# Two-layer transformer with dense and sparse attention and gated feed-forwards, 32 sequences

A Trainium2 kernel in raw Bass, and a series of changes to it. Each change is traced through the code, then its result is given.

Each of 32 turns loads one sequence of 256 tokens by 128 channels and runs an attention over 16 heads, a gated feed-forward, a second attention that gates three branches, and a second feed-forward. PE does the matmuls and transposes, ACT the exponentials and many PSUM copies, DVE the norms, maxima and softmax scaling, Pool the reciprocal roots, bf16 key splits and rotary sums, and SP the loads and stores. Two `misc` PSUM banks are used in turn for short products, and score and output banks also come in pairs. Each attention's softmax denominator is a product column that comes from a column of ones beside the values. Semaphores count upward across turns through `at(i, name, n)`, and DVE and Pool also wait on their own `dve_step` and `pool_step` where one instruction needs an earlier one's result.

## The inputs

The reference program's inputs, by name, type and shape:

~~~text
L0_attn_a_x: float32 [32, 256, 128]
L0_attn_a_W_attn: float32 [384, 128]
L0_attn_a_b_attn: float32 [384]
L0_attn_a_W_proj: float32 [128, 128]
L0_attn_a_b_proj: float32 [128]
L0_attn_b_w_cq: float32 [128, 96]
L0_attn_b_g_qnorm: float32 [96]
L0_attn_b_w_dq_nope: float32 [96, 512]
L0_attn_b_w_dq_rope: float32 [96, 1024]
L0_attn_b_w_ckv: float32 [128, 32]
L0_attn_b_g_kvnorm: float32 [32]
L0_attn_b_w_dk_nope: float32 [32, 512]
L0_attn_b_w_dv: float32 [32, 512]
L0_attn_b_w_krope: float32 [128, 64]
L0_attn_b_w_imp: float32 [128, 1]
L0_attn_b_w_selk: float32 [128, 1536]
L0_attn_b_w_selv: float32 [128, 512]
L0_attn_b_w_wink: float32 [128, 1536]
L0_attn_b_w_winv: float32 [128, 512]
L0_attn_b_w_gate: float32 [128, 3]
L0_attn_b_w_proj: float32 [512, 128]
L0_ffn_w_gate: int32 [384, 128]
L0_ffn_w_up: int32 [384, 128]
L0_ffn_w_down: int32 [128, 384]
~~~

## The kernel

This version passes the check below. Parts that the changes do not touch are left out, as marked.

~~~python
from contextlib import ExitStack
import numpy as np
import concourse.bass as bass
from concourse import mybir
F32 = mybir.dt.float32
BF16 = mybir.dt.bfloat16
I32 = mybir.dt.int32
ALU = mybir.AluOpType
ACT = mybir.ActivationFunctionType
AX_X = mybir.AxisListType.X
NSEQ, T, C = 32, 256, 128
P = 128
TB = T // P
H = 16
DA = C // H
HID = 384
HC = HID // P
QL, KVL = 96, 32
NOPE, ROPE, VD = 32, 64, 32
DB = NOPE + ROPE
KEEP = 32
G = 4
NG = H // G
PARTS = 6
KA = PARTS * DA
SMALL = QL + KVL + ROPE + 3
KR, GT = QL + KVL, QL + KVL + ROPE
BIG = -1e30
FFN_SCALE = 1.0 / 127.0
LN_EPS, RMS_EPS = 1e-5, 1e-6
MISC = [(f"{name}{k}", engine) for name, n, engine in (
# ... lines 32 to 42 left out
MISC_AT = {name: n for n, (name, _) in enumerate(MISC)}
def misc_emptied(engine, before):
    return sum(e == engine for _, e in MISC[:before])
PER_TURN = dict(
# ... lines 47 to 59 left out
FIRST_STORED = 16
def build(nc, a, out):
    ctx = ExitStack()
    with ctx:
        def sb(name, shape, dt=F32):
            return ctx.enter_context(nc.sbuf_tensor(name, shape, dt))
        def bank(name):
            return ctx.enter_context(nc.psum_tensor(name, [P, 512], F32))
        ident = sb("ident", [P, P])
        ident_h = sb("ident_h", [P, P], BF16)
        mask_q = sb("mask_q", [P, P], BF16)
        mask_k = sb("mask_k", [P, P], BF16)
# ... lines 72 to 76 left out
        mean_of = sb("mean_of", [P, P])
        slots = sb("slots", [P, KEEP])
        cosx = sb("cosx", [P, TB, DB])
        sinx = sb("sinx", [P, TB, ROPE])
# ... lines 81 to 89 left out
        wdown = sb("wdown", [P, HC * C])
        wsmall = sb("wsmall", [P, SMALL])
        wimp = sb("wimp", [P, 1])
        wimp_all = sb("wimp_all", [P, P])
        gcol = sb("gcol", [P, 1])
        wq = sb("wq", [QL, H, DB])
        wkv = sb("wkv", [P, 2, H, NOPE])
        wselk = sb("wselk", [P, H, DB])
        wselv = sb("wselv", [P, H, VD])
        wwink = sb("wwink", [P, H, DB])
        wwinv = sb("wwinv", [P, H, VD])
        wproj = sb("wproj", [P, NG, C])
        spare = sb("spare", [P, 4])
        idle = sb("idle", [P, 4])
        x0 = sb("x0", [P, TB, C])
        x1 = sb("x1", [P, TB, C])
        x2 = sb("x2", [P, TB, C])
        x3 = sb("x3", [P, TB, C])
        y = sb("y", [P, TB, C])
        stats = sb("stats", [P, TB, 6])
        mv = sb("mv", [P, TB, 2])
        var = sb("var", [P, 4])
        rstd = sb("rstd", [P, 4])
# ... lines 113 to 115 left out
        rest_q = sb("rest_q", [P, C])
        rest_k = sb("rest_k", [P, C])
        qstack = sb("qstack", [P, TB, H, PARTS, DA], BF16)
        kstack = sb("kstack", [P, TB, H, PARTS, DA], BF16)
        va = sb("va", [P, TB, H, DA + 1])
        negm = sb("negm", [P, TB, H])
        negm_sel = sb("negm_sel", [P, TB, H])
        shift = sb("shift", [48, 4, T], BF16)
        probs = sb("probs", [P, 2, 3, 512])
        rden = sb("rden", [P, 2, TB, G])
        ya = sb("ya", [P, TB, C])
        yaT = sb("yaT", [P, T])
        th = sb("th", [P, 2, T])
        hmid = sb("hmid", [P, 2, T])
        hT = sb("hT", [P, HC, T])
        small = sb("small", [P, TB, SMALL])
        imp = sb("imp", [P, T])
        work = sb("work", [P, T])
        icol = sb("icol", [P, TB])
        rank = sb("rank", [P, TB])
        keep = sb("keep", [P, TB])
        pos = sb("pos", [P, TB])
        onehot = sb("onehot", [P, TB, KEEP])
        z = sb("z", [P, 3])
        zmax = sb("zmax", [P, 1])
# ... lines 141 to 146 left out
        k1full = sb("k1full", [P, TB, H, DB])
        ksfull = sb("ksfull", [KEEP, H, DB])
        swapped = sb("swapped", [P, 2, G, ROPE])
        kr = sb("kr", [P, TB, ROPE])
# ... lines 151 to 155 left out
        kTa = k1T[0:KA, :, :].bitcast(BF16)[:, :, T:2 * T]
        ksT = sb("ksT", [DB, H, KEEP])
        xselT = sb("xselT", [P, KEEP])
        v1 = sb("v1", [P, TB, H, VD + 1])
        vw = sb("vw", [P, TB, H, VD + 1])
        vsel = sb("vsel", [P, NG, G, VD + 1])
        part = k1full[:, :, :, :].rearrange("p n h d -> p (n h d)")\
            .rearrange("p (a n h d) -> p a n h d", a=3, n=TB, h=H)
# ... lines 164 to 168 left out
        s = {name: ctx.enter_context(nc.semaphore(f"s_{name}"))
             for name in (*PER_TURN, "c_loaded", "w_turned", "w_copied", "set_dve", "set_pool")}
        def at(i, name, n):
            return s[name], i * PER_TURN[name] + n + (FIRST_STORED if name == "stored" else 0)
        def halves(ap):
            return ap.bitcast(BF16)[:, 1::2]
        USES = [
# ... lines 176 to 179 left out
        SEL = len(USES)
        GROUPS = [(u, g) for u in range(SEL + 1) for g in range(NG)]
        def misc_count(name):
            n = MISC_AT[name]
            engine = MISC[n][1]
            return f"misc_{engine}", misc_emptied(engine, n + 1)
        TURNED = [
# ... lines 187 to 190 left out
        LOADED = [
# ... lines 192 to 213 left out
        def of_tokens(ap):
            return ap.rearrange("(n p) c -> p n c", p=P)
        block = ctx.enter_context(nc.Block())
        @block.sync
        def _(sp):
            for dst, src in LOADED:
                sp.dma_start(dst, src).then_inc(s["c_loaded"], 16)
            for n, (name, integer, _, k) in enumerate(TURNED):
                if n:
                    sp.wait_ge(s["w_turned"], n)
                src = a[name]
                src = src.rearrange("p (n c) -> p n c", c=P) if src.shape[0] == P else of_tokens(src)
                sp.dma_start((w_int if integer else w_raw)[:, 0:k, :], src).then_inc(s["c_loaded"], 16)
            sp.dma_start(x0[:, :, :], of_tokens(a["L0_attn_a_x"][0, :, :])).then_inc(s["x_loaded"], 16)
            with sp.Fori(0, NSEQ - 1) as i:
                sp.wait_ge(*at(i, "x_used", 1))
                sp.dma_start(x0[:, :, :], of_tokens(a["L0_attn_a_x"][i + 1, :, :])).then_inc(s["x_loaded"], 16)
                sp.wait_ge(*at(i, *misc_count("F1_out0")))
                sp.dma_start(of_tokens(out[i, :, :]), y[:, :, :]).then_inc(s["stored"], 16)
            sp.wait_ge(*at(NSEQ - 1, *misc_count("F1_out0")))
            sp.dma_start(of_tokens(out[NSEQ - 1, :, :]), y[:, :, :]).then_inc(s["stored"], 16)
            sp.wait_ge(*at(NSEQ, "stored", 0))
        @block.tensor
        def _(pe):
            for n, (name, integer, dst, k) in enumerate(TURNED):
                pe.wait_ge(s["c_loaded"], 16 * (len(LOADED) + n + 1))
                if integer:
                    pe.wait_ge(s["set_dve"], n - 1)
                if n:
                    pe.wait_ge(s["w_copied"], n)
# ... lines 244 to 246 left out
            pe.wait_ge(s["w_copied"], len(TURNED))
            pe.wait_ge(s["set_dve"], 4)
            pe.wait_ge(s["set_pool"], 1)
            with pe.Fori(0, NSEQ) as i:
                def fill(name):
                    n = MISC_AT[name]
                    if n >= 2:
                        pe.wait_ge(*at(i, *misc_count(MISC[n - 2][0])))
                    return misc[n % 2]
                def carry_waits():
                    pe.ldweights(ident_h[:, :], tile_position=(0, 0))
                def filled(mm):
                    mm.then_inc(s["misc_full"], 1)
                def taken(name):
                    pe.wait_ge(*at(i, *misc_count(name)))
                def normed(name, k):
                    b = fill(name)
                    pe.wait_ge(*at(i, "xn", k + 1))
                    for tb in range(TB):
                        mm = pe.transpose(b[:, tb * P:(tb + 1) * P], xn[:, tb, :], ident[:, :])
                    filled(mm)
                    taken(name)
                def max_scores(u, g):
                    use = USES[u]
                    k, view = use["k"], use["view"]
                    for t in range(3):
# ... lines 273 to 279 left out
                            pe.matmul(b[:, j * w:(j + 1) * w], view(use["q"][0:k, h, qb * P:(qb + 1) * P]),
                                      view(use["key"][0:k, h, 0:w]), start=(j == 0), stop=False,
                                      skip_group_check=True)
                        diagonal = b[:, :].rearrange("p (j w) -> p j w", w=w)[:, :, w - P:w]
                        pe.matmul(diagonal, ident_h[:, :], mask_q[:, :].unsqueeze(1).broadcast_to((P, len(hs), P)),
                                  start=False, stop=True, skip_group_check=True).then_inc(s["max_scores"], 1)
                def turn_maxima(name, count, m):
                    b = fill(name)
                    pe.wait_ge(*at(i, "max_found", count))
                    for tb in range(TB):
                        mm = pe.transpose(b[0:H, tb * P:(tb + 1) * P], m[:, tb, :], ident[:, :])
                    filled(mm)
                def t_scores(u, g):
                    use = USES[u]
                    k = use["k"]
                    if g == 0:
                        taken(use["m"])
                    for t in range(3):
                        n = 3 * (NG * u + g) + t
# ... lines 299 to 310 left out
                        diagonal = b[:, :].rearrange("p (j w) -> p j w", w=w)[:, :, 0:P]
                        pe.matmul(diagonal, ident_h[:, :], mask_k[:, :].unsqueeze(1).broadcast_to((P, len(hs), P)),
                                  start=False, stop=True, skip_group_check=True).then_inc(s["t_scores"], 1)
                def pv(u, g):
# ... lines 315 to 332 left out
                def turn_heads(name, src, n, sem, count):
                    tb, g = n // NG, n % NG
                    b = fill(f"{name}{n}")
                    pe.wait_ge(*at(i, sem, count))
                    for j in range(G):
                        mm = pe.transpose(b[0:DB, j * P:(j + 1) * P], src[:, tb, G * g + j, :], ident[:, :])
                    filled(mm)
                def project_heads(name, n, lhsT, w, rows):
                    b = fill(name)
                    g = n % NG
                    filled(pe.matmul(b[0:rows, 0:G * DB], lhsT, w[:, G * g:G * g + G, :], start=True, stop=True))
                def ffn(f):
# ... lines 345 to 351 left out
                    for tb in range(TB):
                        for c in range(HC):
                            mm = pe.matmul(b[:, tb * P:(tb + 1) * P], hT[:, c, tb * P:(tb + 1) * P],
                                           wdown[:, c * C:(c + 1) * C], start=(c == 0), stop=(c == HC - 1))
                    filled(mm)
                normed("A_xT0", 0)
                for tb in range(TB):
                    b = fill(f"A_qkv{tb}")
                    filled(pe.matmul(b[:, 0:3 * C], xnT[:, tb * P:(tb + 1) * P], wqkv[:, :], start=True, stop=True))
                for n in range(8):
                    tb, is_k, half = n // 4, n // 2 % 2, n % 2
                    b = fill(f"A_qkT{n}")[0:KA, :].bitcast(BF16)
                    pe.wait_ge(*at(i, "a_k" if is_k else "a_q", tb + 1))
                    carry_waits()
                    stack = kstack if is_k else qstack
                    for j in range(H // 2):
                        mm = pe.transpose(b[:, j * P:(j + 1) * P],
                                          stack[:, tb, half * 8 + j, :, :].rearrange("p s d -> p (s d)"), ident_h[:, :])
                    filled(mm)
                taken("A_qkT7")
                for g in range(NG):
                    max_scores(0, g)
                turn_maxima("A_m0", 3 * NG, negm)
# ... lines 375 to 393 left out
                for tb in range(TB):
                    mm = pe.matmul(b[:, tb * SMALL:(tb + 1) * SMALL], xnT[:, tb * P:(tb + 1) * P], wsmall[:, :],
                                   start=True, stop=True)
                filled(mm)
# ... lines 398 to 401 left out
                for tb in range(TB):
                    mm = pe.matmul(b[:, 0:3], mean_of[:, :], small[:, tb, GT:SMALL], start=(tb == 0), stop=(tb == 1))
                filled(mm)
                b = fill("B_nT0")
# ... lines 406 to 443 left out
                for tb in range(TB):
                    mm = pe.matmul(b[:, 0:KEEP], xn[:, tb, :], onehot[:, tb, :], start=(tb == 0), stop=(tb == 1))
                filled(mm)
                taken("B_sel0")
                for g in range(NG):
                    project_heads(f"B_ks{g}", g, xselT[:, :], wselk, KEEP)
                b = fill("B_vs0")
                for j in range(G):
                    mm = pe.matmul(b[KEEP * j:KEEP * (j + 1), 0:NG * VD], xselT[:, :], wselv[:, j::G, :],
                                   start=True, stop=True)
                filled(mm)
                b = fill("B_ksT0")
                pe.wait_ge(*at(i, "roped", 2 * TB * NG + NG))
                carry_waits()
                for h in range(H):
                    mm = pe.transpose(b[0:DB, h * KEEP:(h + 1) * KEEP], ksfull[:, h, :], ident[0:KEEP, 0:KEEP])
                filled(mm)
                taken("B_wT7")
                for g in range(NG):
                    t_scores(1, g)
                    max_scores(2, g)
                    if g:
                        pv(1, g - 1)
                pv(1, NG - 1)
                taken("B_ksT0")
                for tb in range(TB):
                    n = 9 * NG + tb
                    pe.wait_ge(*at(i, "max_found", n - 1))
                    for h in range(H):
                        mm = pe.matmul(sq[n % 2][:, h * KEEP:(h + 1) * KEEP], halves(qT[:, h, tb * P:(tb + 1) * P]),
                                       halves(ksT[:, h, :]), start=(h == 0), stop=(h == H - 1),
                                       skip_group_check=True)
# ... lines 476 to 484 left out
                for t in range(2):
                    n = 9 * NG + t
                    pe.wait_ge(*at(i, "probs", n - 1))
                    for e in range(2):
# ... lines 489 to 492 left out
                        for j in range(G):
                            mm = pe.matmul(cols[KEEP * j:KEEP * (j + 1), :], ksT[:, G * g + j, :], qT[:, G * g + j, :],
                                           start=False, stop=True, skip_group_check=True)
                    mm.then_inc(s["t_scores"], 1)
# ... lines 497 to 522 left out
        def _(act):
            for n, (name, integer, dst, k) in enumerate(TURNED):
                act.wait_ge(s["w_turned"], n + 1)
                act.activation(dst[:, :], misc[0][:, 0:k * P], ACT.Copy).then_inc(s["w_copied"], 1)
            with act.Fori(0, NSEQ) as i:
                def empty(name, *copies):
                    n = MISC_AT[name]
                    act.wait_ge(*at(i, "misc_full", n + 1))
                    for dst, src in copies:
                        ins = act.activation(dst, src(misc[n % 2]), ACT.Copy)
                    ins.then_inc(s["misc_act"], 1)
                def heads_out(name, dst, n):
                    tb, g = n // NG, n % NG
                    empty(f"{name}{n}", (dst[:, G * g:G * g + G, tb * P:(tb + 1) * P],
                                         lambda b: b[0:DB, :].rearrange("p (j t) -> p j t", t=P)))
                def exps(u, g):
                    n = NG * u + g
                    for t in range(3):
                        act.wait_ge(*at(i, "t_scores", 3 * n + t + 1))
                        if t == 0 and n >= 2:
                            act.wait_ge(*at(i, "pv", n - 1))
                        act.activation(probs[:, n % 2, t, :], sk[(3 * n + t) % 2][:, :], ACT.Exp,
                                       scale=USES[u]["scale"]).then_inc(s["probs"], 1)
                def ffn(f):
                    empty(f"F{f}_xT0", (xnT[:, :], lambda b: b[:, 0:T]))
                    for c in range(HC):
                        n = MISC_AT[f"F{f}_h{c}"]
                        act.wait_ge(*at(i, "misc_full", n + 1))
                        act.activation(th[:, c % 2, :], misc[n % 2][:, 0:T], ACT.Tanh, scale=0.5)\
                            .then_inc(s["tanh"], 1)
# ... lines 553 to 567 left out
                for n in range(2 * TB):
                    tb = n // 2
                    dst = v1[:, tb, :, 0:VD] if n % 2 else k1full[:, tb, :, 0:NOPE]
                    empty(f"B_kv{n}", (dst, lambda b: b[:, :].rearrange("p (h d) -> p h d", h=H)))
                for n in range(TB * NG):
                    heads_out("B_qT", qT, n)
                for n in range(TB * NG):
                    heads_out("B_k1T", k1T, n)
                for tb in range(TB):
                    empty(f"B_vw{tb}", (vw[:, tb, :, 0:VD], lambda b: b[:, :].rearrange("p (h d) -> p h d", h=H)))
                for n in range(TB * NG):
                    heads_out("B_wT", kwT, n)
                empty("B_sel0", (xselT[:, :], lambda b: b[:, 0:KEEP]))
                empty("B_ksT0", (ksT[:, :, :].rearrange("p h t -> p (h t)"), lambda b: b[0:DB, :]))
                for u in (1, 2):
# ... lines 583 to 595 left out
        @block.vector
        def _(dve):
            for n, (name, integer, _, k) in enumerate(TURNED):
                if integer:
                    dve.wait_ge(s["c_loaded"], 16 * (len(LOADED) + n + 1))
                    dve.tensor_scalar(w_raw[:, :, :], w_int[:, :, :], FFN_SCALE, None, ALU.mult)\
                        .then_inc(s["set_dve"], 1)
            dve.tensor_scalar(wq[:, :, :], wq[:, :, :], gcol[0:QL, 0:1], None, ALU.mult)
            dve.tensor_scalar(wkv[QL:P, :, :, :], wkv[QL:P, :, :, :], gcol[QL:P, 0:1], None, ALU.mult)
            dve.tensor_scalar(wsmall[:, KR:GT], wsmall[:, KR:GT], 1.0 / H, None, ALU.mult)
            dve.wait_ge(s["set_pool"], 1)
            for j in range(G):
                dve.memset(vsel[KEEP * j:KEEP * (j + 1), :, j, VD:VD + 1], 1.0)
            for v in (va, v1, vw):
                d = v.shape[3] - 1
                dve.memset(v[:, :, :, d:d + 1], 1.0)
            dve.memset(ones[:, :], 1.0)
            dve.memset(mean_of[:, :], 1.0 / T)
            dve.memset(wimp_all[:, :], 1.0).then_inc(s["dve_step"], 1)
            dve.wait_ge(s["dve_step"], 1)
            dve.memset(spare[:, 0:1], 0.0).then_inc(s["stored"], FIRST_STORED)
            dve.tensor_scalar(wimp_all[:, :], wimp_all[:, :], wimp[:, 0:1], None, ALU.mult).then_inc(s["set_dve"], 1)
            with dve.Fori(0, NSEQ) as i:
                step = [0]
                def then(ins):
                    step[0] += 1
                    ins.then_inc(s["dve_step"], 1)
                    dve.wait_ge(s["dve_step"], i * PER_TURN["dve_step"] + step[0] + 1)
                def full_bank(name):
                    n = MISC_AT[name]
                    dve.wait_ge(*at(i, "misc_full", n + 1))
                    return misc[n % 2]
                def emptied(ins):
                    ins.then_inc(s["misc_dve"], 1)
                def written(name):
                    dve.wait_ge(*at(i, *misc_count(name)))
                def norm(x, k, at_var):
                    for tb in range(TB):
                        ins = dve.bn_stats(stats[:, tb, :], x[:, tb, :])
                    then(ins)
                    dve.memset(spare[:, 1:2], 0.0)
                    for tb in range(TB):
                        ins = dve.bn_aggr(mv[:, tb, :], stats[:, tb, :])
                    then(ins)
                    dve.tensor_scalar(var[:, 0:TB], mv[:, :, 1], LN_EPS, None, ALU.add).then_inc(s["var"], 1)
                    dve.wait_ge(*at(i, "rstd", at_var + 1))
                    for tb in range(TB):
                        ins = dve.tensor_scalar(xn[:, tb, :], x[:, tb, :], mv[:, tb, 0:1], rstd[:, tb:tb + 1],
                                                ALU.subtract, ALU.mult)
                    ins.then_inc(s["xn"], 1)
                def maxima(u, g):
                    for t in range(3):
                        n = 3 * (NG * u + g) + t
                        dve.wait_ge(*at(i, "max_scores", n + 1))
                        h0, k, w = (G * g, G, P) if t == 0 else (G * g + 2 * t - 2, 2, T)
                        dve.tensor_reduce(negm[:, 0 if t == 0 else 1, h0:h0 + k],
                                          sq[n % 2][:, :].rearrange("p (j w) -> p j w", w=w), AX_X, ALU.max,
                                          negate=True).then_inc(s["max_found"], 1)
                def shifts(name, u):
                    b = full_bank(name)
                    then(dve.tensor_copy(shift[0:H, u, :], b[0:H, 0:T]))
                    emptied(dve.tensor_tensor(shift[32:32 + H, u, :], b[0:H, 0:T], shift[0:H, u, :], ALU.subtract))
                def scale_out(u, g, d, dst, by_gate):
                    n = NG * u + g
                    dve.wait_ge(*at(i, "pv", n + 1))
                    rd = rden[:, n % 2, :, :]
                    o = ob[n % 2][:, 0:TB * G * (d + 1)].rearrange("p (n j d) -> p n j d", n=TB, j=G)
                    then(dve.reciprocal(rd, o[:, :, :, d]))
                    if by_gate is not None:
                        then(dve.tensor_scalar(rd, rd, by_gate, None, ALU.mult))
                    dve.tensor_tensor(dst, o[:, :, :, 0:d], rd.unsqueeze(3).broadcast_to((P, TB, G, d)),
                                      ALU.mult).then_inc(s["o_used"], 1)
                def rope(name, n, dst, tb, rows, g):
                    b = full_bank(name)
                    v = b[0:rows, 0:G * DB].rearrange("p (j d) -> p j d", j=G)
                    if n >= 2:
                        dve.wait_ge(*at(i, "roped", n - 1))
                    dve.tensor_tensor(dst, v, cosx[0:rows, tb, :].unsqueeze(1).broadcast_to((rows, G, DB)), ALU.mult)
                    halves_swapped = v[:, :, NOPE:DB].rearrange("p j (e d) -> p j e d", e=2)[:, :, ::-1, :]
                    sines = sinx[0:rows, tb, :].rearrange("p (e d) -> p e d", e=2).unsqueeze(1)
                    emptied(dve.tensor_tensor(
                        swapped[0:rows, n % 2, :, :].rearrange("p j (e d) -> p j e d", e=2), halves_swapped,
                        sines.broadcast_to((rows, G, 2, ROPE // 2)), ALU.mult))
                def ffn(f, x, dst):
                    norm(x, 1 + 2 * f, 1 if f == 0 else 4)
                    for c in range(HC):
                        b = full_bank(f"F{f}_h{c}")
                        dve.wait_ge(*at(i, "tanh", HC * f + c + 1))
                        then(dve.scalar_tensor_tensor(out=hmid[:, c % 2, :], in0=th[:, c % 2, :], scalar=1.0,
                                                      in1=b[:, 0:T], op0=ALU.add, op1=ALU.mult))
                        emptied(dve.scalar_tensor_tensor(out=hT[:, c, :], in0=hmid[:, c % 2, :], scalar=0.5,
                                                         in1=b[:, T:2 * T], op0=ALU.mult, op1=ALU.mult))
                    b = full_bank(f"F{f}_out0")
                    if f:
                        dve.wait_ge(*at(i, "stored", 0))
                    ins = dve.tensor_tensor(dst[:, :, :], b[:, 0:T].rearrange("p (n c) -> p n c", c=C), x[:, :, :],
                                            ALU.add)
                    emptied(ins)
                    written(f"F{f}_out0")
                dve.wait_ge(*at(i, "x_loaded", 16))
                norm(x0, 0, 0)
                for tb in range(TB):
                    b = full_bank(f"A_qkv{tb}")
                    dve.tensor_tensor(va[:, tb, :, 0:DA], b[:, 2 * C:3 * C].rearrange("p (h d) -> p h d", h=H),
                                      bqkv[:, 2 * C:3 * C].rearrange("p (h d) -> p h d", h=H), ALU.add)
                    emptied(dve.tensor_tensor(qk[:, tb, :], b[:, 0:2 * C], bqkv[:, 0:2 * C], ALU.add))
                for tb in range(TB):
                    q = qk[:, tb, 0:C].rearrange("p (h d) -> p h d", h=H)
                    r = rest_q[:, :].rearrange("p (h d) -> p h d", h=H)
                    dve.wait_ge(*at(i, "misc_dve", misc_count(f"A_qkv{tb}")[1]))
                    then(dve.tensor_copy(qstack[:, tb, :, 0:3, :], q.unsqueeze(2).broadcast_to((P, H, 3, DA))))
                    then(dve.tensor_tensor(r, q, qstack[:, tb, :, 0, :], ALU.subtract))
                    then(dve.tensor_copy(qstack[:, tb, :, 3:5, :], r.unsqueeze(2).broadcast_to((P, H, 2, DA))))
                    dve.tensor_tensor(qstack[:, tb, :, 5, :], r, qstack[:, tb, :, 3, :], ALU.subtract)\
                        .then_inc(s["a_q"], 1)
# ... lines 711 to 715 left out
                for g in range(NG):
                    scale_out(0, g, DA, ya[:, :, G * DA * g:G * DA * (g + 1)].rearrange("p n (j d) -> p n j d", j=G),
                              None)
                b = full_bank("A_out0")
                emptied(dve.tensor_tensor(x1[:, :, :], b[:, 0:T].rearrange("p (n c) -> p n c", c=C), x0[:, :, :], ALU.add))
                written("A_out0")
                dve.tensor_tensor(x1[:, :, :], x1[:, :, :], bout[:, :].unsqueeze(1).broadcast_to((P, TB, C)), ALU.add)\
                    .then_inc(s["x_used"], 1)
                dve.wait_ge(*at(i, "x_used", 1))
# ... lines 725 to 749 left out
                then(dve.tensor_tensor(kr_swapped[:, :, :].rearrange("p n (e d) -> p n e d", e=2),
                                       k.rearrange("p n (e d) -> p n e d", e=2)[:, :, ::-1, :],
                                       sinx[:, :, :].rearrange("p n (e d) -> p n e d", e=2), ALU.mult))
                dve.tensor_tensor(kr[:, :, :], kr[:, :, :], kr_swapped[:, :, :], ALU.add).then_inc(s["krope"], 1)
                dve.wait_ge(*at(i, *misc_count("B_imp0")))
                for tb in range(TB):
# ... lines 756 to 761 left out
                    then(dve.tensor_reduce(rank[:, tb:tb + 1], work[:, :], AX_X, ALU.add))
                dve.tensor_scalar(keep[:, :], rank[:, :], float(KEEP), None, ALU.is_lt).then_inc(s["picked"], 1)
                for n in range(TB * NG):
                    tb, g = n // NG, n % NG
# ... lines 766 to 772 left out
                b = full_bank("B_pos0")
                emptied(dve.tensor_copy(pos[:, :], b[:, 0:TB]))
                written("B_pos0")
                for tb in range(TB):
                    ins = dve.tensor_scalar(onehot[:, tb, :], slots[:, :], pos[:, tb:tb + 1], keep[:, tb:tb + 1],
                                            ALU.is_equal, ALU.mult)
                ins.then_inc(s["onehot"], 1)
                for g in range(NG):
                    rope(f"B_ks{g}", 2 * TB * NG + g, ksfull[:, G * g:G * g + G, :], 0, KEEP, g)
                b = full_bank("B_vs0")
                for j in range(G):
                    rows = slice(KEEP * j, KEEP * (j + 1))
                    ins = dve.tensor_copy(vsel[rows, :, j, 0:VD], b[rows, 0:NG * VD].rearrange("p (g d) -> p g d", g=NG))
                emptied(ins)
                for g in range(NG):
                    maxima(2, g)
                    if g:
                        scale_out(1, g - 1, VD, part[:, 0, :, G * (g - 1):G * g, :], gate[:, 0:1])
                scale_out(1, NG - 1, VD, part[:, 0, :, G * (NG - 1):H, :], gate[:, 0:1])
                for tb in range(TB):
                    n = 9 * NG + tb
                    dve.wait_ge(*at(i, "max_scores", n + 1))
                    dve.tensor_reduce(negm_sel[:, tb, :], sq[n % 2][:, :].rearrange("p (h w) -> p h w", w=KEEP), AX_X,
                                      ALU.max, negate=True).then_inc(s["max_found"], 1)
                shifts("B_m30", 2)
                shifts("B_m20", SEL)
                for g in range(NG):
                    scale_out(2, g, VD, part[:, 2, :, G * g:G * g + G, :], gate[:, 2:3])
                for g in range(NG):
                    scale_out(SEL, g, VD, part[:, 1, :, G * g:G * g + G, :], gate[:, 1:2])
                b = full_bank("B_out0")
                emptied(dve.tensor_tensor(x3[:, :, :], b[:, 0:T].rearrange("p (n c) -> p n c", c=C), x2[:, :, :], ALU.add))
                written("B_out0")
                ffn(1, x3, y)
                assert step[0] == PER_TURN["dve_step"], step[0]
        @block.gpsimd
        def _(pool):
            pool.memset(shift[:, :, :], 0.0)
            pool.memset(idle[:, :], 0.0)
            pool.memset(vsel[:, :, :, :], 0.0).then_inc(s["pool_step"], 1)
            pool.memset(minus_half[:, :], -0.5).then_inc(s["set_pool"], 1)
            pool.wait_ge(s["set_pool"], 1)
            with pool.Fori(0, NSEQ) as i:
                step = [0]
                def then(ins):
                    step[0] += 1
                    ins.then_inc(s["pool_step"], 1)
                    pool.wait_ge(s["pool_step"], i * PER_TURN["pool_step"] + step[0] + 1)
                def carry_waits():
                    pool.tensor_tensor(idle[:, 2:3], idle[:, 0:1], idle[:, 1:2], ALU.add)
                def rsqrt(k, n):
                    pool.wait_ge(*at(i, "var", k + 1))
                    pool.tensor_tensor(rstd[:, 0:n], var[:, 0:n], minus_half[:, 0:n], ALU.pow).then_inc(s["rstd"], 1)
                def add_swapped(n, name, dst, rows):
                    pool.wait_ge(*at(i, *misc_count(name)))
                    pool.tensor_tensor(dst, dst, swapped[0:rows, n % 2, :, :], ALU.add).then_inc(s["roped"], 1)
                rsqrt(0, TB)
                for tb in range(TB):
                    k = qk[:, tb, C:2 * C].rearrange("p (h d) -> p h d", h=H)
                    r = rest_k[:, :].rearrange("p (h d) -> p h d", h=H)
                    pool.wait_ge(*at(i, *misc_count(f"A_qkv{tb}")))
                    carry_waits()
                    pool.tensor_copy(kstack[:, tb, :, 3, :], k)
                    pool.tensor_copy(kstack[:, tb, :, 5, :], k)
                    then(pool.tensor_copy(kstack[:, tb, :, 0, :], k))
                    then(pool.tensor_tensor(r, k, kstack[:, tb, :, 0, :], ALU.subtract))
                    carry_waits()
                    pool.tensor_copy(kstack[:, tb, :, 4, :], r)
                    then(pool.tensor_copy(kstack[:, tb, :, 1, :], r))
                    pool.tensor_tensor(kstack[:, tb, :, 2, :], r, kstack[:, tb, :, 1, :], ALU.subtract)\
                        .then_inc(s["a_k"], 1)
                    pool.wait_ge(*at(i, "a_k", tb + 1))
                rsqrt(1, TB)
                rsqrt(2, TB)
                rsqrt(3, 2 * TB)
                pool.wait_ge(*at(i, "krope", 1))
                carry_waits()
                for tb in range(TB):
                    pool.tensor_copy(k1full[:, tb, :, NOPE:DB], kr[:, tb, :].unsqueeze(1).broadcast_to((P, H, ROPE)))\
                        .then_inc(s["k1_full"], 1)
                for w in range(2):
                    for n in range(TB * NG):
                        tb, g = n // NG, n % NG
                        add_swapped(TB * NG * w + n, f"B_{'qw'[w]}{n}", full[:, tb, G * g:G * g + G, NOPE:DB], P)
                for g in range(NG):
                    add_swapped(2 * TB * NG + g, f"B_ks{g}", ksfull[:, G * g:G * g + G, NOPE:DB], KEEP)
                pool.wait_ge(*at(i, "o_used", 3 * NG))
                then(pool.tensor_tensor(part[:, 0, :, :, :], part[:, 0, :, :, :], part[:, 2, :, :, :], ALU.add))
                pool.wait_ge(*at(i, "o_used", 4 * NG))
                pool.tensor_tensor(part[:, 0, :, :, :], part[:, 0, :, :, :], part[:, 1, :, :, :], ALU.add)\
                    .then_inc(s["b_sum"], 1)
                rsqrt(4, TB)
                assert step[0] == PER_TURN["pool_step"], step[0]
def constants():
    import ml_dtypes
    bf16 = ml_dtypes.bfloat16
    i, j = np.arange(P)[:, None], np.arange(P)[None, :]
    row_of = np.zeros((48, H, P), bf16)
    row_of_sel = np.zeros((48, NG, P), bf16)
    for h in range(H):
        for first in (0, 32):
            row_of[first + h, h, :] = 1
            row_of_sel[first + h, h // G, KEEP * (h % G):KEEP * (h % G + 1)] = 1
    token = np.arange(TB)[None, :, None] * P + np.arange(P)[:, None, None]
    freq = (1.0 / np.float32(10000.0) ** (np.arange(0, ROPE, 2, dtype=np.float32) / np.float32(ROPE))).astype(np.float32)
    angle = token.astype(np.float32) * freq
    cos, sin = np.cos(angle).astype(np.float32), np.sin(angle).astype(np.float32)
    return {
# ... lines 881 to 885 left out
        "c_row_of_sel": row_of_sel,
        "c_before": (np.arange(T)[None, None, :] < token).astype(np.float32),
        "c_before_k": (i < j).astype(np.float32),
        "c_slots": np.tile(np.arange(KEEP, dtype=np.float32), (P, 1)),
# ... lines 890 to 892 left out
INPUTS = ["L0_attn_a_x", "L0_attn_a_W_attn", "L0_attn_a_b_attn", "L0_attn_a_W_proj", "L0_attn_a_b_proj",
# ... lines 894 to 897 left out
def kernel(**inputs):
    import concourse.bacc as bacc
    from concourse.bass_utils import run_bass_kernel_spmd
    nc = bacc.Bacc("TRN2", target_bir_lowering=False, num_devices=1)
    arrays = {name: np.ascontiguousarray(inputs[name]) for name in INPUTS}
    arrays.update(constants())
    args = {name: nc.dram_tensor(name, v.shape, mybir.dt.from_np(v.dtype), kind="ExternalInput").ap()
            for name, v in arrays.items()}
    out = nc.dram_tensor("out", (NSEQ, T, C), F32, kind="ExternalOutput").ap()
    build(nc, args, out)
    r = run_bass_kernel_spmd(nc, [arrays], core_ids=[0])
    return r.results[0]["out"]
~~~

## The check

Each version is built for the chip and then run in the instruction-level simulator with its race detector on. The run must end, and the outputs must be finite and agree with the reference within bounds. A version can fail by a data race (a PSUM bank conflict among them), a semaphore race, a deadlock, NaN or inf, wrong values, a read of memory that it has not written, or a refusal by the build. The simulator fills memory that was never written with NaN and refuses most reads of bytes that still belong to an earlier tile.

## Change 1, to the kernel above

~~~diff
--- before.py
+++ after.py
@@ -836,7 +836,6 @@
                     pool.tensor_copy(kstack[:, tb, :, 5, :], k)
                     then(pool.tensor_copy(kstack[:, tb, :, 0, :], k))
                     then(pool.tensor_tensor(r, k, kstack[:, tb, :, 0, :], ALU.subtract))
-                    carry_waits()
                     pool.tensor_copy(kstack[:, tb, :, 4, :], r)
                     then(pool.tensor_copy(kstack[:, tb, :, 1, :], r))
                     pool.tensor_tensor(kstack[:, tb, :, 2, :], r, kstack[:, tb, :, 1, :], ALU.subtract)\
@@ -846,7 +845,6 @@
                 rsqrt(2, TB)
                 rsqrt(3, 2 * TB)
                 pool.wait_ge(*at(i, "krope", 1))
-                carry_waits()
                 for tb in range(TB):
                     pool.tensor_copy(k1full[:, tb, :, NOPE:DB], kr[:, tb, :].unsqueeze(1).broadcast_to((P, H, ROPE)))\
                         .then_inc(s["k1_full"], 1)
~~~

The change removes two of Pool's three `carry_waits` calls, the one before the copy of `r` into `kstack` and the one before the `k1full` copies. Two things are to be checked: whether both copies that read `r` start only after the subtraction that writes `rest_k` has finished, and whether both `k1full` copies start only after `krope` shows `kr` complete.

`then(pool.tensor_tensor(r, k, kstack[:, tb, :, 0, :], ALU.subtract))` increments `pool_step` on completion and makes Pool wait for `i * PER_TURN["pool_step"] + step[0] + 1`. A turn has 7 steps, three per `tb` and one on `part`, and the extra 1 is the setup fill of `vsel`. At `tb = 0` the subtraction is step 2, so the wait asks for 7i + 3, a count that only the subtraction's own increment completes. The copy into part 4 stands directly behind this wait and the copy into part 1 behind that. The Trainium skill (PSUM — Partial Sum Buffer) states that GpSimdE's queue is strict FIFO, so both start after `rest_k` is written.

DVE's add that carries the `krope` increment writes all of `kr[:, :, :]`, both token blocks, in one instruction. `pool.wait_ge(*at(i, "krope", 1))` now stands directly before the first `k1full` copy, and the second follows in the same queue. The removed calls wrote only `idle[:, 2:3]`, so neither copy loses an operand.

Verdict: it passes the check.

Result: the version passed the check.

## Change 2, to the kernel above

~~~diff
--- before.py
+++ after.py
@@ -808,7 +808,6 @@
         @block.gpsimd
         def _(pool):
             pool.memset(shift[:, :, :], 0.0)
-            pool.memset(idle[:, :], 0.0)
             pool.memset(vsel[:, :, :, :], 0.0).then_inc(s["pool_step"], 1)
             pool.memset(minus_half[:, :], -0.5).then_inc(s["set_pool"], 1)
             pool.wait_ge(s["set_pool"], 1)
~~~

The change deletes Pool's zero memset of `idle` from the setup and leaves the other setup memsets as they are. Two things are to be checked: whether `pool_step` still gets the one increment before the loop that `then` counts on, and whether the columns of `idle` that `carry_waits` adds have been written before it reads them.

`pool.memset(vsel[:, :, :, :], 0.0).then_inc(s["pool_step"], 1)` is untouched, and the deleted memset carried no increment. `pool_step` enters the loop at 1. `then` waits for `i * PER_TURN["pool_step"] + step[0] + 1`, so the first step of turn 0 asks for 2: the setup's 1 and that step's own. `set_pool` still comes from the memset of `minus_half`. The counting holds.

`carry_waits` issues `pool.tensor_tensor(idle[:, 2:3], idle[:, 0:1], idle[:, 1:2], ALU.add)`, which reads columns 0 and 1 on 128 partitions and writes column 2. `idle = sb("idle", [P, 4])` only reserves the bytes. In Pool's block the deleted memset filled all four columns ahead of the loop; `carry_waits` itself writes a column that it does not read. The first call, in turn 0 at `tb = 0`, follows the wait on `A_qkv0` and adds two columns of never-written memory, a read that the check refuses. On a chip the sum would land in scratch and leave the output unchanged.

Verdict: it reads memory that it has not written, or goes out of bounds.

Result: the version read memory that it had not written, or went out of bounds.

~~~text
RuntimeError: Attempt to read data for sbuf tensor idle (id: 41) accessed memory that's uninitialized
~~~

## Change 3, on top of change 1

~~~diff
--- before.py
+++ after.py
@@ -100,7 +100,6 @@
         wwinv = sb("wwinv", [P, H, VD])
         wproj = sb("wproj", [P, NG, C])
         spare = sb("spare", [P, 4])
-        idle = sb("idle", [P, 4])
         x0 = sb("x0", [P, TB, C])
         x1 = sb("x1", [P, TB, C])
         x2 = sb("x2", [P, TB, C])
@@ -253,8 +252,8 @@
                     if n >= 2:
                         pe.wait_ge(*at(i, *misc_count(MISC[n - 2][0])))
                     return misc[n % 2]
-                def carry_waits():
-                    pe.ldweights(ident_h[:, :], tile_position=(0, 0))
+                def on_constant():
+                    pe.wait_ge(s["set_dve"], 4)
                 def filled(mm):
                     mm.then_inc(s["misc_full"], 1)
                 def taken(name):
@@ -286,6 +285,7 @@
                 def turn_maxima(name, count, m):
                     b = fill(name)
                     pe.wait_ge(*at(i, "max_found", count))
+                    on_constant()
                     for tb in range(TB):
                         mm = pe.transpose(b[0:H, tb * P:(tb + 1) * P], m[:, tb, :], ident[:, :])
                     filled(mm)
@@ -362,7 +362,7 @@
                     tb, is_k, half = n // 4, n // 2 % 2, n % 2
                     b = fill(f"A_qkT{n}")[0:KA, :].bitcast(BF16)
                     pe.wait_ge(*at(i, "a_k" if is_k else "a_q", tb + 1))
-                    carry_waits()
+                    on_constant()
                     stack = kstack if is_k else qstack
                     for j in range(H // 2):
                         mm = pe.transpose(b[:, j * P:(j + 1) * P],
@@ -454,7 +454,7 @@
                 filled(mm)
                 b = fill("B_ksT0")
                 pe.wait_ge(*at(i, "roped", 2 * TB * NG + NG))
-                carry_waits()
+                on_constant()
                 for h in range(H):
                     mm = pe.transpose(b[0:DB, h * KEEP:(h + 1) * KEEP], ksfull[:, h, :], ident[0:KEEP, 0:KEEP])
                 filled(mm)
@@ -633,7 +633,7 @@
                     for tb in range(TB):
                         ins = dve.bn_stats(stats[:, tb, :], x[:, tb, :])
                     then(ins)
-                    dve.memset(spare[:, 1:2], 0.0)
+                    dve.wait_ge(s["set_pool"], 1)
                     for tb in range(TB):
                         ins = dve.bn_aggr(mv[:, tb, :], stats[:, tb, :])
                     then(ins)
@@ -808,7 +808,6 @@
         @block.gpsimd
         def _(pool):
             pool.memset(shift[:, :, :], 0.0)
-            pool.memset(idle[:, :], 0.0)
             pool.memset(vsel[:, :, :, :], 0.0).then_inc(s["pool_step"], 1)
             pool.memset(minus_half[:, :], -0.5).then_inc(s["set_pool"], 1)
             pool.wait_ge(s["set_pool"], 1)
@@ -818,8 +817,8 @@
                     step[0] += 1
                     ins.then_inc(s["pool_step"], 1)
                     pool.wait_ge(s["pool_step"], i * PER_TURN["pool_step"] + step[0] + 1)
-                def carry_waits():
-                    pool.tensor_tensor(idle[:, 2:3], idle[:, 0:1], idle[:, 1:2], ALU.add)
+                def on_constant():
+                    pool.wait_ge(s["set_pool"], 1)
                 def rsqrt(k, n):
                     pool.wait_ge(*at(i, "var", k + 1))
                     pool.tensor_tensor(rstd[:, 0:n], var[:, 0:n], minus_half[:, 0:n], ALU.pow).then_inc(s["rstd"], 1)
@@ -831,7 +830,6 @@
                     k = qk[:, tb, C:2 * C].rearrange("p (h d) -> p h d", h=H)
                     r = rest_k[:, :].rearrange("p (h d) -> p h d", h=H)
                     pool.wait_ge(*at(i, *misc_count(f"A_qkv{tb}")))
-                    carry_waits()
                     pool.tensor_copy(kstack[:, tb, :, 3, :], k)
                     pool.tensor_copy(kstack[:, tb, :, 5, :], k)
                     then(pool.tensor_copy(kstack[:, tb, :, 0, :], k))
~~~

The change deletes `idle` and the remaining `carry_waits` and puts waits on the setup semaphores `set_dve` and `set_pool` on PE and DVE, one replacing the `spare` memset in `norm`. Two things are to be checked: whether both `bn_aggr` instructions read `stats` only after both `bn_stats` have finished, and whether all PE transposes of `qstack`, `kstack` and `ksfull` stay behind `a_q`, `a_k` and `roped`.

In `norm`, `then(ins)` attaches a `dve_step` increment to the second `bn_stats` and makes DVE wait for its completion. The first `bn_stats` stands ahead of it in DVE's FIFO queue, so a whole DVE instruction and this wait lie between its write and the first `bn_aggr`. The deleted memset wrote only `spare[:, 1:2]` and carried no increment, so the step numbers stay. `dve.wait_ge(s["set_pool"], 1)` adds a wait that Pool's one setup increment satisfies.

On PE, `pe.wait_ge(*at(i, "a_k" if is_k else "a_q", tb + 1))` stands before the eight transposes of each `n`, and a wait for `roped` at 2·2·4 + 4 = 20 in the turn stands before the sixteen of `ksfull`. PE pulls an LDWEIGHTS ahead of in-flight matmuls only, and none of these transposes is in flight until the wait is met. `on_constant` asks for `set_dve` at 4, which PE already reached before the loop. The dropped `ldweights` fed nothing, since every transpose names its own input and identity. Pool's copies of `k` still follow the wait on `A_qkv{tb}`.

Verdict: it passes the check.

Result: the version passed the check.

## Change 4, on top of change 3

~~~diff
--- before.py
+++ after.py
@@ -121,11 +121,11 @@
         negm_sel = sb("negm_sel", [P, TB, H])
         shift = sb("shift", [48, 4, T], BF16)
         probs = sb("probs", [P, 2, 3, 512])
-        rden = sb("rden", [P, 2, TB, G])
+        rden = sb("rden", [P, TB, G])
         ya = sb("ya", [P, TB, C])
         yaT = sb("yaT", [P, T])
         th = sb("th", [P, 2, T])
-        hmid = sb("hmid", [P, 2, T])
+        hmid = sb("hmid", [P, T])
         hT = sb("hT", [P, HC, T])
         small = sb("small", [P, TB, SMALL])
         imp = sb("imp", [P, T])
@@ -658,12 +658,11 @@
                 def scale_out(u, g, d, dst, by_gate):
                     n = NG * u + g
                     dve.wait_ge(*at(i, "pv", n + 1))
-                    rd = rden[:, n % 2, :, :]
                     o = ob[n % 2][:, 0:TB * G * (d + 1)].rearrange("p (n j d) -> p n j d", n=TB, j=G)
-                    then(dve.reciprocal(rd, o[:, :, :, d]))
+                    then(dve.reciprocal(rden[:, :, :], o[:, :, :, d]))
                     if by_gate is not None:
-                        then(dve.tensor_scalar(rd, rd, by_gate, None, ALU.mult))
-                    dve.tensor_tensor(dst, o[:, :, :, 0:d], rd.unsqueeze(3).broadcast_to((P, TB, G, d)),
+                        then(dve.tensor_scalar(rden[:, :, :], rden[:, :, :], by_gate, None, ALU.mult))
+                    dve.tensor_tensor(dst, o[:, :, :, 0:d], rden[:, :, :].unsqueeze(3).broadcast_to((P, TB, G, d)),
                                       ALU.mult).then_inc(s["o_used"], 1)
                 def rope(name, n, dst, tb, rows, g):
                     b = full_bank(name)
@@ -681,9 +680,9 @@
                     for c in range(HC):
                         b = full_bank(f"F{f}_h{c}")
                         dve.wait_ge(*at(i, "tanh", HC * f + c + 1))
-                        then(dve.scalar_tensor_tensor(out=hmid[:, c % 2, :], in0=th[:, c % 2, :], scalar=1.0,
+                        then(dve.scalar_tensor_tensor(out=hmid[:, :], in0=th[:, c % 2, :], scalar=1.0,
                                                       in1=b[:, 0:T], op0=ALU.add, op1=ALU.mult))
-                        emptied(dve.scalar_tensor_tensor(out=hT[:, c, :], in0=hmid[:, c % 2, :], scalar=0.5,
+                        emptied(dve.scalar_tensor_tensor(out=hT[:, c, :], in0=hmid[:, :], scalar=0.5,
                                                          in1=b[:, T:2 * T], op0=ALU.mult, op1=ALU.mult))
                     b = full_bank(f"F{f}_out0")
                     if f:
@@ -830,10 +829,12 @@
                     k = qk[:, tb, C:2 * C].rearrange("p (h d) -> p h d", h=H)
                     r = rest_k[:, :].rearrange("p (h d) -> p h d", h=H)
                     pool.wait_ge(*at(i, *misc_count(f"A_qkv{tb}")))
+                    on_constant()
                     pool.tensor_copy(kstack[:, tb, :, 3, :], k)
                     pool.tensor_copy(kstack[:, tb, :, 5, :], k)
                     then(pool.tensor_copy(kstack[:, tb, :, 0, :], k))
                     then(pool.tensor_tensor(r, k, kstack[:, tb, :, 0, :], ALU.subtract))
+                    on_constant()
                     pool.tensor_copy(kstack[:, tb, :, 4, :], r)
                     then(pool.tensor_copy(kstack[:, tb, :, 1, :], r))
                     pool.tensor_tensor(kstack[:, tb, :, 2, :], r, kstack[:, tb, :, 1, :], ALU.subtract)\
@@ -843,6 +844,7 @@
                 rsqrt(2, TB)
                 rsqrt(3, 2 * TB)
                 pool.wait_ge(*at(i, "krope", 1))
+                on_constant()
                 for tb in range(TB):
                     pool.tensor_copy(k1full[:, tb, :, NOPE:DB], kr[:, tb, :].unsqueeze(1).broadcast_to((P, H, ROPE)))\
                         .then_inc(s["k1_full"], 1)
~~~

The change reduces `rden` and `hmid` from two alternating buffers to one each and adds three `on_constant` waits on Pool. Two things are to be checked: whether each `reciprocal` overwrites `rden` only after the previous `scale_out` has finished reading it, and whether each write of `hmid` in `ffn` comes only after the previous chunk's product has finished reading it.

With `by_gate` None, `scale_out` issues a `reciprocal` into `rden`, waits for it through `then`, and issues a product that reads `rden` and increments `o_used`. For `u = 0` the calls `g = 0` and `g = 1` follow each other. Call 1 starts with `dve.wait_ge(*at(i, "pv", n + 1))`, a count of 2, which reports PE's product in `ob[1]` and nothing about DVE. The last wait on DVE itself is the one behind reciprocal 0, ahead of product 0. Reciprocal 1 then writes the same TB·G = 8 floats per partition that product 0 reads, with product 0 unconfirmed. The Trainium skill (VectorE: DVE Perf Modes) calls the drain between DVE ops a start-to-start gap and no data fence, so queue order does not stand in for the wait. The write races the read.

`hmid` has the same fault. The second product of chunk c reads it and increments `misc_dve`, while chunk c + 1 waits on `misc_full` and `tanh`, which report PE and ACT. Attention A comes before both feed-forwards in the turn, so `rden` is met first.

Verdict: it fails with a data race.

Result: the version failed with a data race.

~~~text
RaceCondition: Single-core race (core 0)
WRITE(rden) without proper synchronization with prior op READ(rden) which is DVE instruction #53, but this WRITE is only synchronized with DVE instructions through #52.
Prior Instruction I-2222 : DVE TensorTensor wait:S[s_dve_step]>=R[DVE_tmp_2219] out=[dt.float32@ya_set:[[256, 128], [128, 2], [1, 32]]] in=[dt.float32@ob0_set:[[512, 128], [9, 8], [1, 8]], dt.float32@rden_set:[[8, 128], [1, 8], [0, 8]]] op=AluOpType.mult  update:S[s_o_used]++1
Current Instruction I-2226 : DVE Reciprocal wait:S[s_pv]>=R[DVE_tmp_2223] out=[dt.float32@rden_set:[[8, 128], [1, 8]]] in=[dt.float32@ob1_set+8:[[512, 128], [9, 8]]]  update:S[s_dve_step]++1
~~~

## Change 5, on top of change 3

~~~diff
--- before.py
+++ after.py
@@ -362,7 +362,6 @@
                     tb, is_k, half = n // 4, n // 2 % 2, n % 2
                     b = fill(f"A_qkT{n}")[0:KA, :].bitcast(BF16)
                     pe.wait_ge(*at(i, "a_k" if is_k else "a_q", tb + 1))
-                    on_constant()
                     stack = kstack if is_k else qstack
                     for j in range(H // 2):
                         mm = pe.transpose(b[:, j * P:(j + 1) * P],
@@ -454,7 +453,6 @@
                 filled(mm)
                 b = fill("B_ksT0")
                 pe.wait_ge(*at(i, "roped", 2 * TB * NG + NG))
-                on_constant()
                 for h in range(H):
                     mm = pe.transpose(b[0:DB, h * KEEP:(h + 1) * KEEP], ksfull[:, h, :], ident[0:KEEP, 0:KEEP])
                 filled(mm)
@@ -602,10 +600,6 @@
                         .then_inc(s["set_dve"], 1)
             dve.tensor_scalar(wq[:, :, :], wq[:, :, :], gcol[0:QL, 0:1], None, ALU.mult)
             dve.tensor_scalar(wkv[QL:P, :, :, :], wkv[QL:P, :, :, :], gcol[QL:P, 0:1], None, ALU.mult)
-            dve.tensor_scalar(wsmall[:, KR:GT], wsmall[:, KR:GT], 1.0 / H, None, ALU.mult)
-            dve.wait_ge(s["set_pool"], 1)
-            for j in range(G):
-                dve.memset(vsel[KEEP * j:KEEP * (j + 1), :, j, VD:VD + 1], 1.0)
             for v in (va, v1, vw):
                 d = v.shape[3] - 1
                 dve.memset(v[:, :, :, d:d + 1], 1.0)
@@ -830,10 +824,12 @@
                     k = qk[:, tb, C:2 * C].rearrange("p (h d) -> p h d", h=H)
                     r = rest_k[:, :].rearrange("p (h d) -> p h d", h=H)
                     pool.wait_ge(*at(i, *misc_count(f"A_qkv{tb}")))
+                    on_constant()
                     pool.tensor_copy(kstack[:, tb, :, 3, :], k)
                     pool.tensor_copy(kstack[:, tb, :, 5, :], k)
                     then(pool.tensor_copy(kstack[:, tb, :, 0, :], k))
                     then(pool.tensor_tensor(r, k, kstack[:, tb, :, 0, :], ALU.subtract))
+                    on_constant()
                     pool.tensor_copy(kstack[:, tb, :, 4, :], r)
                     then(pool.tensor_copy(kstack[:, tb, :, 1, :], r))
                     pool.tensor_tensor(kstack[:, tb, :, 2, :], r, kstack[:, tb, :, 1, :], ALU.subtract)\
@@ -843,6 +839,7 @@
                 rsqrt(2, TB)
                 rsqrt(3, 2 * TB)
                 pool.wait_ge(*at(i, "krope", 1))
+                on_constant()
                 for tb in range(TB):
                     pool.tensor_copy(k1full[:, tb, :, NOPE:DB], kr[:, tb, :].unsqueeze(1).broadcast_to((P, H, ROPE)))\
                         .then_inc(s["k1_full"], 1)
~~~

The change removes two PE `on_constant` waits, adds three on Pool, and deletes from DVE's setup the scaling of `wsmall`, the `set_pool` wait and the `vsel` memsets. Two things are to be checked: whether `vsel[..., VD]` holds the ones that the softmax denominators need, and whether `wsmall[:, KR:GT]` carries the factor `1.0 / H` when PE multiplies by it.

Pool's setup fills all of `vsel` with 0.0. The deleted loop put 1.0 into column `VD` = 32 for rows `KEEP * j` to `KEEP * (j + 1)`. Inside the turn DVE copies into `vsel[rows, :, j, 0:VD]`, columns 0 to 31, so column 32 stays zero on all 128 rows. `scale_out(SEL, g, VD, ...)` takes `o[:, :, :, d]` with d = 32 as its denominators. Each is a sum of probabilities times that column, hence 0, and `dve.reciprocal(rd, o[:, :, :, d])` puts infinity into all 128 · 8 elements of its half of `rden`. The uses 0 to 2 stay finite, because `for v in (va, v1, vw)` still writes their ones.

`wsmall[:, KR:GT]`, columns 128 to 191, also loses `1.0 / H`, so PE's product with `wsmall[:, :]` is 16 times too large there. That second fault gives finite wrong numbers, which show only when outputs are compared; the infinite reciprocals arise in turn 0, before that. The waits taken from PE asked for `set_dve` at 4, already reached before the loop.

Verdict: it produces NaN or inf.

Result: the version produced NaN or inf.

~~~text
NonfiniteError: rden has 1024 nonfinite elements, 100%
~~~
